# A change to a kernel

A Trainium2 kernel in raw Bass. Each change is traced through the code before it is run; then its result is given, and at the end why.

## The inputs

The reference program's inputs, by name, type and shape:

~~~text
x: float32 [8, 256, 1024]
ctx_4096: float32 [8, 256, 1024]
pos_BxS2: int32 [8, 256]
mask_BxSxS2_ik0: int32 [8, 256, 256]
L0_xattn_Wq: float32 [1024, 4096]
L0_xattn_Wk: float32 [1024, 1024]
L0_xattn_Wv: float32 [1024, 1024]
L0_xattn_Wo: float32 [4096, 1024]
L0_ffn_qweight: int32 [128, 1024]
L0_ffn_qzeros: int32 [8, 128]
L0_ffn_scales: float32 [8, 1024]
L0_ffn_bias: float32 [1024]
~~~

## The kernel

This version passes the check below. Parts that the changes do not touch are left out, as marked.

~~~python
from contextlib import ExitStack
import numpy as np
import concourse.bass as bass
from concourse import mybir
ALU = mybir.AluOpType
ACT = mybir.ActivationFunctionType
F32 = mybir.dt.float32
F32R = mybir.dt.float32r
I32 = mybir.dt.int32
U8 = mybir.dt.uint8
AX = mybir.AxisListType
P = 128
E = 1024
KT = E // P
B, S = 8, 256
H, KVH, D = 32, 8, 128
# ... lines 17 to 22 left out
NW = 512
# ... lines 24 to 31 left out
BITS = 4
NIB = 32 // BITS
# ... lines 34 to 42 left out
def rope_table():
    steps = np.arange(0, D, 2, dtype=np.float32) / np.float32(D)
    inv_freq = np.float32(1) / np.power(THETA, steps.astype(np.float64)).astype(np.float32)
    freqs = np.arange(MAX_POS, dtype=np.float32)[:, None] * inv_freq[None]
# ... lines 47 to 53 stand in the diff
    with ExitStack() as stack:
        def sem(name):
            return stack.enter_context(nc.semaphore(name))
        def dram(name, shape):
            return nc.dram_tensor(name, shape, F32, kind="Internal").ap()
        def sb(name, shape, dt):
            return stack.enter_context(nc.sbuf_tensor(name, shape, dt))
        identity = sb("identity", [P, P], F32)
        xring = [sb(f"xring{i}", [P, E], F32) for i in range(2)]
        wraw = [sb(f"wraw{i}", [P, E], F32) for i in range(2)]
        idx = sb("idx", [P, 2 * TT], I32)
        idx_neg = sb("idx_neg", [P, 2 * TT], I32)
# ... lines 66 to 72 left out
        ps = stack.enter_context(nc.psum_tensor("ps", [P, 8, NW], F32))
        with ExitStack() as early:
            def sb_ab(name, shape, dt):
                return early.enter_context(nc.sbuf_tensor(name, shape, dt))
# ... lines 77 to 81 left out
            scores = sb_ab("scores", [P, HB * 2 * NW], F32)
            probs = sb_ab("probs", [P, 2, 2, 2, S], F32)
            rope_tmp = sb_ab("rope_tmp", [P, 2, NW], F32)
# ... lines 85 to 88 left out
            ahead = [sb_ab(f"ahead{i}", [P, E], F32) for i in range(2)]
        with ExitStack() as late:
            def sb_c(name, shape, dt):
                return late.enter_context(nc.sbuf_tensor(name, shape, dt))
            a_parts = sb_c("a_parts", [P, 2, 2, E], F32R)
            b_parts = sb_c("b_parts", [P, 2, 2, NW], F32R)
            dense = sb_c("dense", [P, 4, E], F32)
            rows = sb_c("rows", [P, 16, E], F32)
            w_parts = sb_c("w_parts", [P, KT, 2, E], F32R)
# ... lines 98 to 103 stand in the diff
        xc_dram = dram("xc_scratch", [8, P, 2, CT])
        rope_dram = dram("rope_scratch", [HALVES, 2, P, 2, CT])
        left_dram = dram("left_scratch", [7, HALVES * PAIRS, P, 2, S])
        sq_dram = dram("sq_scratch", [4, P, 4, S])
        act_v = act_t[:, :].rearrange("p (l k t) -> p l k t", l=2, k=KT)
        wv_parts = q_t[:, :].rearrange("p (k l c) -> p k l c", k=KT, l=2)
# ... lines 110 to 115 left out
        score_v = scores[:, 0:2 * E].rearrange("p (r j n) -> p r j n", r=2, j=2)
        squares = [scores[:, i * E:(i + 1) * E] for i in range(2)]
        mask_add = scores[:, 2 * E:4 * E].rearrange("p (b n) -> p b n", b=HB)
        cring = [scores[:, i * E:(i + 1) * E].rearrange("p (k c) -> p k c", k=KT) for i in range(2)]
        cring_wv = [scores[:, i * E:(i + 1) * E].rearrange("p (a c) -> p a c", a=2) for i in range(2)]
        gathered = scores[:, 2 * E:4 * E].rearrange("p (t c) -> p t c", t=TT)
# ... lines 122 to 124 left out
        x_tile = [b.rearrange("p (k t) -> p k t", k=KT) for b in xbuf]
# ... lines 126 to 129 left out
        rope_half = [rope_tmp, s_buf[:, 0:2 * NW].rearrange("p (a n) -> p a n", a=2)]
        moments = [probs[:, :, :, :, :].rearrange("p a b c k -> p (a b c k)").rearrange("p (i t) -> p i t", i=2),
                   scores[:, 2 * E:4 * E].rearrange("p (i t) -> p i t", i=2)]
        moment_rows = o_buf[0:2 * TT, 0, 0, :, :].rearrange("t a k -> t (a k)").rearrange("t (i p) -> t i p", p=P)[:, 0:2, :]
        rope_q = o_buf[:, :, :, :, :].rearrange("p a b c k -> p a (b c k)").rearrange("p c (w t) -> p c w t", w=2)
        s_sums = s_buf[:, :].rearrange("p (o t) -> p o t", o=5)
# ... lines 136 to 141 stand in the diff
        ident_in, pos_in, mask_in = sem("ident_in"), sem("pos_in"), sem("mask_in")
        c_in = [sem(f"c_in{i}") for i in range(2)]
        wv_in = [sem(f"wv_in{i}") for i in range(4)]
# ... lines 145 to 154 left out
        dense_in, bias_in = sem("dense_in"), sem("bias_in")
# ... lines 156 to 159 left out
        o_stored, sums_stored = [sem(f"o_stored{i}") for i in range(2)], sem("sums_stored")
# ... lines 161 to 176 left out
        tail_turned, tail_hi, tail_lo = sem("tail_turned"), sem("tail_hi"), sem("tail_lo")
        av_done, o_copied, comb_done = sem("av_done"), sem("o_copied"), sem("comb_done")
        left_hi, left_lo = sem("left_hi"), sem("left_lo")
# ... lines 180 to 185 stand in the diff
        ffn_done, ffn_added, biased = sem("ffn_done"), sem("ffn_added"), sem("biased")
        block = stack.enter_context(nc.Block())
        def products(eng, dst, left, right, ks, first, last):
            for k in ks:
                lh, ll = left(k)
                rh, rl = right(k)
                eng.matmul(dst, lh, rh, start=(k == first), stop=False)
                eng.matmul(dst, lh, rl, start=False, stop=False)
                mm = eng.matmul(dst, ll, rh, start=False, stop=(k == last))
# ... lines 195 to 207 left out
        RIGHT_SUMS = {M1: ALU.add, M7: ALU.add, M4: ALU.subtract, M3: ALU.subtract, M6: ALU.add}
        EVEN, ODD = 0, 8
        M_TO = {M1: ((ODD, 1, ALU.add),),
                M7: ((EVEN, 0, ALU.add),),
                M4: ((EVEN, 0, ALU.add), (ODD, 0, ALU.add)),
                M5: ((EVEN, 0, ALU.subtract), (EVEN, 1, ALU.add)),
                M3: ((EVEN, 1, ALU.add), (ODD, 1, ALU.add)),
                M2: ((ODD, 0, ALU.add), (ODD, 1, ALU.subtract)),
                M6: ((ODD, 1, ALU.add),)}
        def spared(m):
            return len(M_TO[m]) == 2, sum(len(M_TO[i]) == 2 for i in range(m))
        def rights_in(s):
            n = s // 2 + 1
            return (n + min(n, PAIRS // 2)) * 16
        def sums_before(s):
# ... lines 223 to 229 stand in the diff
            def load_ring(item):
                if item >= 2:
                    sp.wait_ge(c_lo, item - 1)
                if C_WV1 <= item < C_H1:
                    sp.dma_start(cring_wv[item % 2], wv[1, item - C_WV1]).then_inc(c_in[item % 2], 16)
                elif item >= C_WV0:
                    sp.dma_start(cring_wv[item % 2], wv[0, item - C_WV0]).then_inc(c_in[item % 2], 16)
                else:
                    t = item if item < TT else item - C_H1 + TT
                    sp.dma_start(cring[item % 2], ctx_t[t]).then_inc(c_in[item % 2], 16)
# ... lines 240 to 247 left out
            def load_piece(i):
# ... lines 249 to 252 left out
                sp.dma_start(x_pair[i % 4], x_pieces[i]).then_inc(x_in[i % 4], 16)
# ... lines 254 to 256 left out
            def load_tile(t):
# ... lines 258 to 261 left out
                sp.dma_start(x_tile[t % 4], x_tiles[t]).then_inc(x_in[t % 4], 16)
# ... lines 263 to 270 left out
            for a in range(4):
                sp.dma_start(wv_raw[a], wv[0, a]).then_inc(wv_in[a], 16)
            load_ring(1)
            sp.dma_start(idx[:, :], pos).then_inc(pos_in, 16)
# ... lines 275 to 303 left out
            def load_moments(half):
                sp.dma_start(moments[half], mean_dram[:, half * HT:(half + 1) * HT].rearrange("i (a t) -> a i t", a=1)
                             .broadcast_to([P, 2, HT])).then_inc(moments_in[half], 16)
# ... lines 307 to 345 left out
            def load_v(g, b, half):
                cols = slice(g * D, (g + 1) * D) if isinstance(g, int) else bass.ds(g * D, D)
                sp.dma_start(v_parts[:, b, :, :, :].bitcast(F32),
                             v_dram[half * HB + b, :, :, :, cols]).then_inc(v_in[b], 16)
# ... lines 350 to 369 left out
            def store_outputs(q, hp, bb):
                sp.wait_ge(o_copied, q * 2 + 2)
                hold(sp)
                sp.dma_start(left_dram[A11, hp, :, bb, :], o_buf[:, bb, 0, 0, :]).then_inc(o_stored[bb], 16)
                sp.dma_start(left_dram[A22, hp, :, bb, :], o_buf[:, bb, 1, 1, :]).then_inc(o_stored[bb], 16)
            def store_sums(q, hp, bb):
                sp.wait_ge(comb_done, q + 1)
                hold(sp)
                sp.dma_start(left_dram[0:5, hp, :, bb, :].rearrange("o d t -> d o t"), s_sums).then_inc(sums_stored, 16)
# ... lines 379 to 427 left out
            def load_left(s):
                m, p = s // PAIRS, s % PAIRS
                if s < 2:
                    sp.wait_ge(x_lo, TT)
                    for i in range(2):
                        sp.wait_ge(o_stored[i], (17 + s) * 32)
                    sp.wait_ge(sums_stored, (34 + 2 * s) * 16)
# ... lines 435 to 439 left out
            def load_right(s):
# ... lines 441 to 447 left out
                if m == M1:
                    sp.dma_start(raw[:, 0:NW], wo[p, 0, :, 0:NW]).then_inc(right_in[s % 2], 16)
                    sp.dma_start(raw[:, NW:E], wo[p, 1, :, NW:E]).then_inc(right_in[s % 2], 16)
                elif m in (M7, M6):
                    sp.dma_start(raw[:, :], wo[p, 1 if m == M7 else 0]).then_inc(right_in[s % 2], 16)
                elif m == M4:
                    sp.dma_start(blocks, wo[p, :, :, 0:NW].rearrange("j d c -> d j c")).then_inc(right_in[s % 2], 16)
                elif m == M3:
                    sp.dma_start(blocks, wo[p, :, :, NW:E].rearrange("j d c -> d j c")).then_inc(right_in[s % 2], 16)
                elif m == M5:
                    sp.dma_start(raw[:, 0:NW], wo[p, 1, :, NW:E]).then_inc(right_in[s % 2], 16)
                else:
                    sp.dma_start(raw[:, 0:NW], wo[p, 0, :, 0:NW]).then_inc(right_in[s % 2], 16)
            attention(0, 0, first=True)
            with sp.Fori(1, 7) as G:
                attention(G, 0)
            attention(7, 0, switch=True)
# ... lines 465 to 470 stand in the diff
                    q = 62 + (s - 5) // 2
                    store_outputs(q, 31, q % 2)
                if s in (6, 9):
                    q = 62 + (s - 6) // 3
                    store_sums(q, 31, q % 2)
                if s < 20:
# ... lines 477 to 490 stand in the diff
            for r in range(16):
                if r < 15:
                    sp.wait_ge(ffn_added, 2 * r + 2)
                    sp.dma_start(o_rows[row_tile(r)], rows[:, r, :]).then_inc(out_stored, 16)
                else:
                    for n in range(2):
                        sp.wait_ge(ffn_added, 2 * r + n + 1)
                        sp.dma_start(o_rows[row_tile(r)][:, n * NW:(n + 1) * NW], rows[:, r, n * NW:(n + 1) * NW]
# ... lines 499 to 501 left out
        def _(pe):
# ... lines 503 to 521 left out
            def key_unit(k, head):
# ... lines 523 to 525 left out
                products(pe, kv_bank(k), lambda i: [wq_t[:, head % 2, i, l, :] for l in range(2)],
                         lambda i: [act_v[:, l, i, c * CT:(c + 1) * CT] for l in range(2)],
                         range(KT), 0, KT - 1).then_inc(kv_done, 1)
# ... lines 529 to 545 left out
            for t in range(TT):
                value_unit(V_H0_N1 + t, items=C_WV1 if t == 0 else None)
                if t == 2:
                    pe.wait_ge(ln_ready, 1)
                    pe.transpose(ps[0:2 * TT, BK_Q, 0:P], mean_var[:, :, 0], identity[:, :])
                    pe.transpose(ps[0:2 * TT, BK_Q, P:2 * P], inv_std[:, :], identity[:, :]).then_inc(moments_turned, 1)
# ... lines 552 to 641 left out
            for m, (j, c) in enumerate(TILES):
# ... lines 643 to 651 left out
                products(pe, ps[:, BK_Q + m % 2, :], lambda k: [wq_t[:, j, k, l, :] for l in range(2)],
                         lambda k: [act_v[:, l, k, c * CT:(c + 1) * CT] for l in range(2)],
                         range(KT), 0, KT - 1).then_inc(q_done, 1)
# ... lines 655 to 661 left out
            def block_step(m, p, s, slot):
# ... lines 663 to 667 left out
                for i in range(8):
                    if begins:
                        if m > 0:
                            pe.wait_ge(m_out, 8 * (m - 1) + i + 1)
# ... lines 672 to 679 left out
                    dst = ps[:, i, :]
# ... lines 681 to 693 left out
            def y_fill(f):
                r = f // 2
                pe.wait_ge(y_norm, r + 1)
                if f < 2:
                    pe.wait_ge(m_out, 48 + f + 1)
                else:
                    pe.wait_ge(y_lo, f - 1)
                for i in range(4):
                    k = 4 * (f % 2) + i
                    mm = pe.transpose(ps[:, f % 2, i * P:(i + 1) * P], xn[r % 4][:, k * P:(k + 1) * P], identity[:, :])
                mm.then_inc(y_done, 1)
# ... lines 705 to 710 stand in the diff
                    else:
# ... lines 712 to 719 stand in the diff
                dense(r)
                if r + 2 < 16:
                    y_fill(2 * (r + 2))
                    y_fill(2 * (r + 2) + 1)
        @block.scalar
        def _(act):
            def ring_hi(item):
                act.wait_ge(c_in[item % 2], (item // 2 + 1) * 16)
                if C_WV1 <= item < C_H1 or item >= C_WV0:
                    a = item - (C_WV1 if item < C_H1 else C_WV0)
                    act.wait_ge(kv_done, V_H0_N0 + TT if item < C_H1 else V_H1_N1 + TT)
                    act.activation(wv_parts[:, 2 * a:2 * a + 2, 0, :], cring_wv[item % 2], ACT.Copy).then_inc(c_hi, 1)
# ... lines 732 to 735 left out
                act.activation(act_v[:, 0, :, t * P:(t + 1) * P], cring[item % 2], ACT.Copy).then_inc(c_hi, 1)
            def head_hi(i, count, freed=None):
# ... lines 738 to 740 left out
                act.activation(wq_t[:, i % 2, :, 0, :], w_raw[i % 2], ACT.Copy).then_inc(w_hi, 1)
            def value_hi(k):
# ... lines 743 to 745 left out
                act.activation(kv_out[k % 4][:, 0, :], ps[:, BK_KV[k % 4], :], ACT.Copy).then_inc(kv_hi, 1)
            def store_unit(k):
                act.wait_ge(kv_lo, k + 1)
                src = kv_out[k % 4].bitcast(F32)
                if is_value(k):
# ... lines 751 to 753 left out
                    dst = v_dram[b, :, kt, :, n * NW:(n + 1) * NW]
                else:
                    half, u = (0, k - K_H0) if k < V_H0_N1 else (1, k - K_H1)
                    dst = k_dram[u // 2, half * 2 + u % 2]
                act.dma_start(dst, src).then_inc(kv_stored[k % 4], 16)
            def key_hi(k, count):
                act.wait_ge(k_sum, count)
                act.wait_ge(kv_stored[k % 4], stores_before(k))
                act.activation(kv_out[k % 4][:, 0, :], rope_half[k % 2][:, 0, :], ACT.Copy, scale=SCALE).then_inc(kv_hi, 1)
            def table_cos(f):
# ... lines 764 to 767 left out
                act.activation(rope[:, f % 4 // 2, 0, (f % 2) * 2 * P:(f % 2 + 1) * 2 * P].rearrange("p (t q) -> p t q", t=2),
                               ps[:, BK_T + f % 2, :].rearrange("p (t w q) -> p t w q", t=2, w=2)[:, :, 0, :],
                               ACT.Copy).then_inc(tb_cos, 1)
            def tile_hi(t):
                act.wait_ge(x_centred, 8 + t + 1)
                act.wait_ge(kv_done, V_H1_N0 + t + 1)
                act.activation(act_v[:, 0, :, t * P:(t + 1) * P], x_tile[t % 4], ACT.Copy).then_inc(x_hi, 1)
            def split_next(i):
                act.wait_ge(q_done, 62 + 2 * (i // 4))
                act.wait_ge(next_in[i], 16)
                act.activation(next_rows(i, 0), next_raw[i % 4], ACT.Copy).then_inc(next_hi, 1)
            ring_hi(0)
            for a in range(4):
                act.wait_ge(wv_in[a], 16)
                act.activation(wv_parts[:, 2 * a:2 * a + 2, 0, :], wv_raw[a], ACT.Copy).then_inc(wv_hi, 1)
# ... lines 783 to 825 left out
            def query_hi(tile, m, scored=None):
# ... lines 827 to 830 left out
                act.activation(q_parts[:, c, j, 0, :], rope_tmp[:, 0, :], ACT.Copy).then_inc(q_hi, 1)
            def exponents(G, u8):
                par = u8 % 2
                for j in range(2):
                    act.wait_ge(max_done, G * 16 + (2 * u8 + j + 1))
                    for qt in range(2):
                        e = act.activation(probs[:, par, j, qt, :], score_v[:, par, j, qt * S:(qt + 1) * S], ACT.Exp,
                                           bias=neg_max[:, par, j, qt:qt + 1], scale=-1.0,
# ... lines 839 to 848 left out
            def turned_hi(G, u8, first=False):
# ... lines 850 to 852 left out
                act.activation(probs_t[u8 % 2][:, 0, :, :, :].rearrange("p a k n -> p (a k n)"), pt_raw[:, u8 % 2, :],
                               ACT.Copy).then_inc(pt_hi, 1)
            def tail_high(u8):
                act.wait_ge(tail_turned, u8 - 3)
                act.wait_ge(av_done, TAIL + (u8 - 5))
                for kt in range(2):
                    bank = (BK_Q if u8 < 7 else BK_S[1]) + kt
                    act.activation(probs_t[u8 % 2][:, 0, :, kt, :], ps[:, bank, :].rearrange("p (a n) -> p a n", a=4),
                                   ACT.Copy).then_inc(tail_hi, 1)
            def step_hi(s):
# ... lines 863 to 867 left out
                act.activation(a_parts[:, s % 2, 0, :], xring[s % 2][:, :], ACT.Copy).then_inc(left_hi, 1)
# ... lines 869 to 872 left out
                act.activation(b_parts[:, s % 2, 0, :], wraw[s % 2][:, 0:NW], ACT.Copy).then_inc(right_hi, 1)
# ... lines 874 to 921 left out
            with act.Fori(1, 7) as G:
                attention(G)
            attention(7, switch=True)
# ... lines 925 to 937 stand in the diff
                for i in range(8):
                    if i < 7:
                        act.wait_ge(m_done, 7 * m + i + 1)
                    else:
                        act.wait_ge(step_done, (m + 1) * PAIRS)
                    act.activation(spare[:, i, :], ps[:, i, :], ACT.Copy).then_inc(m_spared, 1)
            for s in range(2, STEPS):
                step_hi(s)
                if s % PAIRS == 0:
# ... lines 947 to 953 stand in the diff
                    act.activation(ln_tmp[:, 1, 0:8], ln_tmp[:, 0, 0:8], ACT.Sqrt).then_inc(ln_root, 1)
            def dense_fill_hi(f):
# ... lines 956 to 959 left out
                else:
                    act.wait_ge(ffn_done, 2 * (r - 1))
                act.activation(x2t[r % 2][:, 0, k:k + 4, :], ps[:, f % 2, :].rearrange("p (k t) -> p k t", k=4),
                               ACT.Copy).then_inc(y_hi, 1)
# ... lines 964 to 969 left out
        def _(dve):
            chain = [0]
            def ring_lo(item):
                dve.wait_ge(c_hi, item + 1)
                if C_WV1 <= item < C_H1 or item >= C_WV0:
                    a = item - (C_WV1 if item < C_H1 else C_WV0)
                    dst, hi, src = (wv_parts[:, 2 * a:2 * a + 2, 1, :], wv_parts[:, 2 * a:2 * a + 2, 0, :],
                                    cring_wv[item % 2])
                else:
                    t = item % TT if item < TT else item - C_H1
                    dst, hi, src = (act_v[:, 1, :, t * P:(t + 1) * P], act_v[:, 0, :, t * P:(t + 1) * P],
                                    cring[item % 2])
                dve.tensor_tensor(dst, src, hi.bitcast(F32), ALU.subtract).then_inc(c_lo, 1)
            def head_lo(i):
                dve.wait_ge(w_hi, i + 1)
                dve.tensor_tensor(wq_t[:, i % 2, :, 1, :], w_raw[i % 2], wq_t[:, i % 2, :, 0, :].bitcast(F32),
                                  ALU.subtract).then_inc(w_lo, 1)
            def value_lo(k):
                dve.wait_ge(kv_hi, k + 1)
                dve.tensor_tensor(kv_out[k % 4][:, 1, :], ps[:, BK_KV[k % 4], :], kv_out[k % 4][:, 0, :].bitcast(F32),
                                  ALU.subtract).then_inc(kv_lo, 1)
            def rotate(tmp, bank, c, done):
                dve.tensor_tensor(tmp[:, 0, :], ps[:, bank, :], rope[:, c, 0, :], ALU.mult)
                dve.tensor_tensor(tmp[0:HD2, 1, :], ps[HD2:D, bank, :], rope[HD2:D, c, 1, :], ALU.mult)
                dve.tensor_tensor(tmp[HD2:D, 1, :], ps[0:HD2, bank, :], rope[0:HD2, c, 1, :],
                                  ALU.mult).then_inc(done, 1)
# ... lines 996 to 1006 left out
            def key_lo(k):
                dve.wait_ge(kv_hi, k + 1)
                dve.scalar_tensor_tensor(kv_out[k % 4][:, 1, :], rope_half[k % 2][:, 0, :], SCALE,
                                         kv_out[k % 4][:, 0, :].bitcast(F32), ALU.mult, ALU.subtract).then_inc(kv_lo, 1)
# ... lines 1011 to 1015 left out
            def inverse_std(which, first, n):
# ... lines 1017 to 1022 left out
                dve.tensor_scalar(ln_tmp[:, 0, tiles], mean_var[:, tiles, 1], EPS, None, ALU.add).then_inc(ln_var, 1)
# ... lines 1024 to 1027 left out
                dve.tensor_tensor(w, y, y, ALU.mult).then_inc(ln_chain, 1)
                dve.wait_ge(ln_chain, chain[0] + 2)
                dve.tensor_tensor(w, w, v, ALU.mult).then_inc(ln_chain, 1)
                dve.wait_ge(ln_chain, chain[0] + 3)
                dve.tensor_scalar(w, w, -0.5, 1.5, ALU.mult, ALU.add).then_inc(ln_chain, 1)
                dve.wait_ge(ln_chain, chain[0] + 4)
                dve.tensor_tensor(inv_std[:, tiles], y, w, ALU.mult).then_inc(ln_ready, 1)
# ... lines 1035 to 1039 left out
            def tile_lo(t):
                dve.wait_ge(x_hi, t + 1)
                dve.tensor_tensor(act_v[:, 1, :, t * P:(t + 1) * P], x_tile[t % 4],
                                  act_v[:, 0, :, t * P:(t + 1) * P].bitcast(F32), ALU.subtract).then_inc(x_lo, 1)
            def rest_of_next(i):
                dve.wait_ge(next_hi, i + 1)
                dve.tensor_tensor(next_rows(i, 1), next_raw[i % 4], next_rows(i, 0).bitcast(F32),
                                  ALU.subtract).then_inc(next_lo, 1)
# ... lines 1048 to 1052 left out
            for a in range(4):
                dve.wait_ge(wv_hi, a + 1)
                dve.tensor_tensor(wv_parts[:, 2 * a:2 * a + 2, 1, :], wv_raw[a],
                                  wv_parts[:, 2 * a:2 * a + 2, 0, :].bitcast(F32), ALU.subtract).then_inc(wv_lo, 1)
            ring_lo(1)
            dve.wait_ge(pos_in, 16)
            dve.tensor_scalar(idx_neg[:, :], idx[:, :], 0, MAX_POS, ALU.is_lt, ALU.mult).then_inc(idx_step, 1)
            dve.wait_ge(idx_step, 1)
            dve.tensor_tensor(idx[:, :], idx[:, :], idx_neg[:, :], ALU.add).then_inc(idx_step, 1)
# ... lines 1062 to 1118 left out
            def set_mask(b, half):
                dve.tensor_scalar(mask_add[:, b, :], mask8[:, half, b, :], 0, MASKED, ALU.is_equal, ALU.mult).then_inc(mask_set, 1)
# ... lines 1121 to 1138 left out
            def step_lo(s):
                dve.wait_ge(left_hi, s + 1)
                dve.tensor_tensor(a_parts[:, s % 2, 1, :], xring[s % 2][:, :], a_parts[:, s % 2, 0, :].bitcast(F32),
                                   ALU.subtract).then_inc(left_lo, 1)
# ... lines 1143 to 1148 left out
            def out_copy(G, u8, fresh=False):
                par, slot = u8 % 2, u8 // 2 % 2
                dve.wait_ge(av_done, G * UPG + (u8 + 1))
                if par == 0 and not fresh:
                    dve.wait_ge(o_stored[slot], G * 64 + u8 // 4 * 32)
                    dve.wait_ge(comb_done, G * 4 + (u8 // 2 - 1))
                dve.tensor_copy(o_buf[:, slot, par, :, :].rearrange("p j (q a i) -> p (j q) a i", q=2, a=4),
                                ps[:, BK_O + par, :].rearrange("p (a n i) -> p n a i", a=4, n=4)).then_inc(o_copied, 1)
            def next_head_lo(j, count):
                dve.wait_ge(w_hi, count)
                dve.tensor_tensor(wq_t[:, j, :, 1, :], w_raw[j], wq_t[:, j, :, 0, :].bitcast(F32),
                                  ALU.subtract).then_inc(w_lo, 1)
# ... lines 1161 to 1234 left out
            def product_out(m):
                two, before = spared(m)
                for i in range(8):
                    if two:
                        dve.wait_ge(m_spared, 8 * before + i + 1)
# ... lines 1240 to 1244 left out
                    dst = rows[:, base + i, n * NW:(n + 1) * NW]
                    if op == ALU.add:
                        dve.tensor_tensor(dst, ps[:, i, :], dst, ALU.add).then_inc(m_out, 1)
                    else:
                        dve.tensor_tensor(dst, dst, ps[:, i, :], ALU.subtract).then_inc(m_out, 1)
            def product_again(m, i):
# ... lines 1251 to 1274 stand in the diff
            for s in range(2, STEPS):
                if s % PAIRS == 1 and s > PAIRS:
                    m = s // PAIRS - 1
# ... lines 1278 to 1281 left out
                    product_out(m)
                step_lo(s)
                if s > PAIRS and 2 <= s % PAIRS < 6:
# ... lines 1285 to 1301 stand in the diff
                if s == 92:
                    inverse_std(1, 0, 8)
                if 94 <= s < 98:
                    y_normalize(s - 94)
            product_out(M6)
            def dense_fill_lo(f):
                r, k = f // 2, 4 * (f % 2)
                dve.wait_ge(y_hi, f + 1)
                dve.tensor_tensor(x2t[r % 2][:, 1, k:k + 4, :], ps[:, f % 2, :].rearrange("p (k t) -> p k t", k=4),
                                  x2t[r % 2][:, 0, k:k + 4, :].bitcast(F32), ALU.subtract).then_inc(y_lo, 1)
            for f in range(4):
                dense_fill_lo(f)
            for r in range(16):
                if 1 <= r < 4:
                    for t in range(5 + 3 * r, min(8 + 3 * r, 16)):
                        row_stats(t)
# ... lines 1318 to 1326 stand in the diff
                    dense_fill_lo(2 * (r + 2))
                    dense_fill_lo(2 * (r + 2) + 1)
                if r + 4 < 16:
                    y_normalize(r + 4)
        @block.gpsimd
        def _(pool):
            def gather(half):
                for t in range(TT):
                    i = half * TT + t
                    pool.indirect_dma_start(gathered[:, t, :], None, table,
                                            bass.IndirectOffsetOnAxis(ap=idx[:, i:i + 1], axis=0)).then_inc(table_in, 16)
            def rope_sum(tmp, wait, value, done):
                pool.wait_ge(wait, value)
                pool.tensor_tensor(tmp[:, 0, :], tmp[:, 0, :], tmp[:, 1, :], ALU.add).then_inc(done, 1)
# ... lines 1341 to 1352 left out
            def centre_piece(i):
# ... lines 1354 to 1356 left out
                pool.tensor_tensor(x_pair[i % 4], x_pair[i % 4], mean, ALU.subtract).then_inc(x_centred, 1)
            def centre_tile(t):
                pool.wait_ge(x_in[t % 4], (10 if t % 4 < 2 else 2) * 16 + (t // 4 + 1) * 16)
                mean = moments[0][:, 0, t * P:(t + 1) * P].rearrange("p (a t) -> p a t", a=1).broadcast_to([P, KT, P])
                pool.tensor_tensor(x_tile[t % 4], x_tile[t % 4], mean, ALU.subtract).then_inc(x_centred, 1)
# ... lines 1362 to 1377 left out
            def query_lo(tile, m):
                j, c = tile
                pool.wait_ge(q_hi, m + 1)
                pool.tensor_tensor(q_parts[:, c, j, 1, :], rope_tmp[:, 0, :], q_parts[:, c, j, 0, :].bitcast(F32),
                                   ALU.subtract).then_inc(q_lo, 1)
            def turned_lo(G, u8):
                pool.wait_ge(pt_hi, G * UPG + (u8 + 1))
                hi, lo = [probs_t[u8 % 2][:, l, :, :, :].rearrange("p a k n -> p (a k n)") for l in range(2)]
                pool.tensor_tensor(lo, pt_raw[:, u8 % 2, :], hi.bitcast(F32), ALU.subtract).then_inc(pt_lo, 1)
            def combine(q, slot, part, fresh=False):
                a11, a12, a21, a22 = [o_buf[:, slot, a, j, :] for a in range(2) for j in range(2)]
                if part == 0:
                    pool.wait_ge(o_copied, q * 2 + 2)
                    if not fresh:
                        pool.wait_ge(sums_stored, q * 16)
                    pool.tensor_tensor(s_sums[:, L_M1, :], a11, a22, ALU.add)
                    pool.tensor_tensor(s_sums[:, L_M7, :], a12, a22, ALU.subtract)
                else:
                    pool.tensor_tensor(s_sums[:, L_M5, :], a11, a12, ALU.add)
                    pool.tensor_tensor(s_sums[:, L_M2, :], a21, a22, ALU.add)
                    pool.tensor_tensor(s_sums[:, L_M6, :], a21, a11, ALU.subtract).then_inc(comb_done, 1)
            def step_lo(s):
                pool.wait_ge(right_hi, s + 1)
                pool.tensor_tensor(b_parts[:, s % 2, 1, :], wraw[s % 2][:, 0:NW], b_parts[:, s % 2, 0, :].bitcast(F32),
                                  ALU.subtract).then_inc(right_lo, 1)
            def right_summed(s):
# ... lines 1404 to 1410 left out
                pool.tensor_tensor(wraw[s % 2][:, 0:NW], one, two, RIGHT_SUMS[m]).then_inc(right_sum, 1)
# ... lines 1412 to 1440 left out
            for s in range(2, STEPS):
                step_lo(s)
                if s + 1 < STEPS:
                    right_summed(s + 1)
# ... lines 1445 to 1454 stand in the diff
    x = np.asarray(inputs["x"])
    tiles = x.reshape(HALVES * TT, P, KT, P)[:TT].transpose(0, 3, 2, 1)
    pieces = x.reshape(HALVES, 2, CT, KT // 2, 2, P)[1].transpose(0, 2, 4, 3, 1).reshape(KT, P, 2, CT)
    laid = {**inputs, "x_tiles": tiles, "x_pieces": pieces}
    a = {name: np.asarray(laid[name]) for name in _INS}
    a["ctx_4096"] = a["ctx_4096"].reshape(HALVES * TT, P, KT, P).transpose(0, 3, 2, 1)
    a["pos_BxS2"] = a["pos_BxS2"].reshape(HALVES * TT, P).T
    a["L0_xattn_Wq"] = a["L0_xattn_Wq"].reshape(KT, P, H, D).transpose(2, 1, 0, 3)
    a["L0_xattn_Wk"] = a["L0_xattn_Wk"].reshape(KT, P, KVH, D).transpose(2, 1, 0, 3)
    a["L0_xattn_Wv"] = a["L0_xattn_Wv"].reshape(KT // 2, 2, P, 2, NW).transpose(3, 0, 2, 1, 4)
    a["L0_xattn_Wo"] = a["L0_xattn_Wo"].reshape(PAIRS, 2, D, E)
    return a
def kernel(**inputs):
    import concourse.bacc as bacc
    from concourse.bass_utils import run_bass_kernel_spmd
    nc = bacc.Bacc("TRN2", target_bir_lowering=False, num_devices=1, dynamic_dma_scratch_size=8192)
# ... lines 1471 to 1476 stand in the diff
    build(nc, *args, out)
    result = run_bass_kernel_spmd(nc, [arrays], core_ids=[0])
    return result.results[0]["out"]
~~~

## The check

Each version is built for the chip and then run in the instruction-level simulator with its race detector on. The run must end, and the outputs must be finite and agree with the reference within bounds. A version can fail by a data race, a semaphore race, a deadlock, NaN or inf, wrong values, a read of memory that it has not written, or a refusal by the build. The simulator fills memory that was never written with NaN and refuses most reads of bytes that still belong to an earlier tile. The race detector takes semaphore waits and drains, with what follows from them, as order. Queue order serves between TensorE's matmuls and transposes, except in the row-tile case below; on another engine it does not order a compute instruction's write after an earlier compute instruction's read, whatever the distance. It also counts as data races, when nothing orders them, two engines on one PSUM bank and 32-partition quadrant, reads included; two matmuls from different row tiles of one tiling mode into one bank and quadrant; and two Pool instructions in which different Q7 cores both read or both write the same 16 partitions, the cores being counted from each operand's start partition. A wait on an engine's compute instruction covers its earlier compute instructions. Most reads of SBUF or PSUM bytes last written under another tensor's name are refused, padding included.

## Change 1, to the kernel above

~~~diff
--- before.py
+++ after.py
@@ -47,7 +47,8 @@
     cos = np.cos(freqs.astype(np.float64)).astype(np.float32)
     sin = np.sin(freqs.astype(np.float64)).astype(np.float32)
     return np.concatenate([cos, cos, sin, -sin], axis=1)
-def build(nc, x, ctx_t, x_tiles, x_pieces, pos, mask, wq, wk, wv, wo, qweight, qzeros, scales, bias, table, ident, out):
+def build(nc, x, ctx_t, x_tiles, x_pieces, pos, mask, wq, wk, wv, wo, qweight, qzeros, scales, bias, table, ident, shifts,
+          out):
     x_rows = x.rearrange("b s e -> (b s) e").rearrange("(r p) e -> r p e", p=P)
     o_rows = out.rearrange("b s e -> (b s) e").rearrange("(r p) e -> r p e", p=P)
     mask_rows = mask.rearrange("(h b) (q p) k -> h p b q k", p=P, b=HB)
@@ -98,6 +99,7 @@
             zero_words = sb_c("zero_words", [P, E // NIB], I32)
             bias_rows = sb_c("bias_rows", [P, E], F32)
             spare = sb_c("spare", [P, 8, NW], F32)
+            shift_col = sb_c("shift_col", [P, 1], I32)
         k_dram = dram("k_scratch", [KVH, B // 2, P, 2, CT])
         v_dram = dram("v_scratch", [B, P, 2, 2, KVH * D])
         mean_dram = dram("mean_scratch", [2, HALVES * HT])
@@ -136,6 +138,7 @@
         w_raw = [b[:, :].rearrange("p (k d) -> p k d", k=KT) for b in wraw]
         mask_i = o_buf[:, :, :, :, :].bitcast(I32).rearrange("p a b c k -> p a b c k")
         packed, scale_rows = dense[:, 0, :].bitcast(I32), dense[:, 1, :]
+        partial = [spare[:, i, :] for i in range(4)]
         zeros_f, w_full = dense[:, 2, :].bitcast(I32), dense[:, 3, :]
         xn = [dense[:, i, :] for i in range(4)]
         x2t = [a_parts[:, i, :, :].rearrange("p l (k t) -> p l k t", k=KT) for i in range(2)]
@@ -180,6 +183,8 @@
         right_sum, right_hi, right_lo = sem("right_sum"), sem("right_hi"), sem("right_lo")
         step_done, m_done, m_out = sem("step_done"), sem("m_done"), sem("m_out")
         m_spared, m_added = sem("m_spared"), sem("m_added")
+        x_done, x_scaled, x_added, shifts_in = sem("x_done"), sem("x_scaled"), sem("x_added"), sem("shifts_in")
+        scales_in = sem("scales_in")
         z_step, dq_step, wf_full, wf_hi, wf_lo = sem("z_step"), sem("dq_step"), sem("wf_full"), sem("wf_hi"), sem("wf_lo")
         y_norm, y_done, y_hi, y_lo = sem("y_norm"), sem("y_done"), sem("y_hi"), sem("y_lo")
         held = sem("held")
@@ -223,7 +228,9 @@
             m, p = s // PAIRS, s % PAIRS
             return sum(PAIRS for i in range(m) if i in RIGHT_SUMS) + (p if m in RIGHT_SUMS else 0)
         STEPS = 7 * PAIRS
-        DENSE_AT = (25, 28, 34, 37, 40, 43, 54, 57)
+        WHOLE = (0, 1)
+        SPLIT = tuple(g for g in range(KT) if g not in WHOLE)
+        DENSE_AT = (24, 28, 34, 38, 42, 54, 58, 70)
         @block.sync
         def _(sp):
             sp.dma_start(identity[:, :], ident).then_inc(ident_in, 16)
@@ -465,6 +472,24 @@
             with sp.Fori(8, 15) as G:
                 attention(G, 1)
             attention(15, 1, last=True)
+            def load_group(g):
+                if g == 0:
+                    sp.dma_start(shift_col[:, :], shifts).then_inc(shifts_in, 16)
+                else:
+                    sp.wait_ge(wf_full, g)
+                rows16 = P // KT
+                sp.dma_start(packed, qweight[g * rows16:(g + 1) * rows16, :].rearrange("r (a n) -> r a n", a=1)
+                             .broadcast_to([rows16, NIB, E])).then_inc(dense_in, 16)
+                sp.dma_start(zero_words[:, :], qzeros[g:g + 1, :].rearrange("g (a w) -> g a w", a=1)
+                             .broadcast_to([1, P, E // NIB])).then_inc(dense_in, 16)
+                if g not in WHOLE:
+                    sp.dma_start(scale_rows, scales[g:g + 1, :].rearrange("g (a n) -> g a n", a=1)
+                                 .broadcast_to([1, P, E])).then_inc(dense_in, 16)
+            def load_scales():
+                sp.wait_ge(wf_full, KT)
+                for j, g in enumerate(WHOLE):
+                    sp.dma_start(dense[:, j, :], scales[g:g + 1, :].rearrange("g (a n) -> g a n", a=1)
+                                 .broadcast_to([1, P, E])).then_inc(scales_in, 16)
             for s in range(4, STEPS):
                 load_step(s)
                 if s in (5, 7):
@@ -477,14 +502,11 @@
                     r = (s - 4 + 8) % 16
                     sp.dma_start(rows[:, r, :], x_rows[row_tile(r)]).then_inc(rows_in[r // 8], 16)
                 if s == 20:
-                    sp.dma_start(packed, qweight).then_inc(dense_in, 16)
-                if s == 21:
-                    sp.dma_start(scale_rows, scales.rearrange("r (a n) -> r a n", a=1).broadcast_to([KT, P // KT, E])
-                                 ).then_inc(dense_in, 16)
-                if s == 22:
-                    sp.dma_start(zero_words[:, :],
-                                 qzeros.rearrange("g (a w) -> g a w", a=1).broadcast_to([KT, P // KT, E // NIB])
-                                 ).then_inc(dense_in, 16)
+                    load_group(0)
+                if s - 3 in DENSE_AT[:-1]:
+                    load_group(DENSE_AT.index(s - 3) + 1)
+                if s - 3 == DENSE_AT[-1]:
+                    load_scales()
                 if s == 23:
                     sp.dma_start(bias_rows[:, :], bias.rearrange("(a n) -> a n", a=1).broadcast_to([P, E])
                                  ).then_inc(bias_in, 16)
@@ -705,6 +727,15 @@
             def dense(r):
                 pe.wait_ge(y_lo, 2 * r + 2)
                 for n in range(2):
+                    for j, g in enumerate(WHOLE):
+                        q = 4 * r + 2 * n + j
+                        if q < 2:
+                            pe.wait_ge(m_out, 48 + 6 + j + 1)
+                        else:
+                            pe.wait_ge(x_scaled, q - 1)
+                        dst, cols = ps[:, 6 + j, :], slice(n * NW, (n + 1) * NW)
+                        pe.matmul(dst, x2t[r % 2][:, 0, g, :], w_parts[:, g, 0, cols], start=True, stop=False)
+                        pe.matmul(dst, x2t[r % 2][:, 1, g, :], w_parts[:, g, 0, cols], start=False, stop=True).then_inc(x_done, 1)
                     bank = 2 + 2 * (r % 2) + n
                     if r < 2:
                         pe.wait_ge(m_out, 48 + bank + 1)
@@ -712,8 +743,9 @@
                         pe.wait_ge(ffn_added, 2 * (r - 2) + n + 1)
                     products(pe, ps[:, bank, :], lambda k: [x2t[r % 2][:, l, k, :] for l in range(2)],
                              lambda k: [w_parts[:, k, l, n * NW:(n + 1) * NW] for l in range(2)],
-                             range(KT), 0, KT - 1).then_inc(ffn_done, 1)
-            pe.wait_ge(wf_lo, KT)
+                             SPLIT, SPLIT[0], SPLIT[-1]).then_inc(ffn_done, 1)
+            pe.wait_ge(wf_full, KT)
+            pe.wait_ge(wf_lo, len(SPLIT))
             for f in range(4):
                 y_fill(f)
             for r in range(16):
@@ -925,13 +957,13 @@
             with act.Fori(8, 15) as G:
                 attention(G)
             attention(15, last=True)
-            def dense_hi(i):
-                if i == 0:
+            def dense_hi(g):
+                if g == SPLIT[0]:
                     for s in range(2):
                         act.wait_ge(o_stored[s], 32 * 32)
                     act.wait_ge(sums_stored, 64 * 16)
-                act.wait_ge(wf_full, i + 1)
-                act.activation(w_parts[:, i, 0, :], w_full, ACT.Copy).then_inc(wf_hi, 1)
+                act.wait_ge(wf_full, g + 1)
+                act.activation(w_parts[:, g, 0, :], w_full, ACT.Copy).then_inc(wf_hi, 1)
             def product_copied(m, n):
                 if n > 0:
                     act.wait_ge(m_added, 8 * n)
@@ -947,7 +979,7 @@
                     two, n = spared(s // PAIRS - 1)
                     if two:
                         product_copied(s // PAIRS - 1, n)
-                if s - 1 in DENSE_AT:
+                if s - 1 in DENSE_AT and DENSE_AT.index(s - 1) in SPLIT:
                     dense_hi(DENSE_AT.index(s - 1))
                 if s == 92:
                     act.wait_ge(ln_var, 2)
@@ -1251,24 +1283,51 @@
                 base, n, op = M_TO[m][1]
                 dst = rows[:, base + i, n * NW:(n + 1) * NW]
                 dve.tensor_tensor(dst, dst, spare[:, i, :], op).then_inc(m_added, 1)
-            def dense_full(i):
-                if i > 0:
-                    dve.wait_ge(wf_lo, i)
-                dve.tensor_scalar(w_full.bitcast(I32), packed, BITS * i, 2 ** BITS - 1, ALU.logical_shift_right,
+            def dense_full(g):
+                before = sum(i < g for i in SPLIT)
+                dve.wait_ge(dense_in, 48 * (g + 1) - 16 * sum(i <= g for i in WHOLE))
+                for i in range(NIB):
+                    dve.tensor_scalar(zeros_f.rearrange("p (w i) -> p w i", i=NIB)[:, :, i], zero_words[:, :],
+                                      BITS * i, 2 ** BITS - 1, ALU.logical_shift_right,
+                                      ALU.bitwise_and).then_inc(z_step, 1)
+                if before > 0:
+                    dve.wait_ge(wf_lo, before)
+                if g == 0:
+                    dve.wait_ge(shifts_in, 16)
+                dve.tensor_tensor(w_full.bitcast(I32), packed, shift_col[:, :].broadcast_to([P, E]),
+                                  ALU.logical_shift_right).then_inc(dq_step, 1)
+                dve.wait_ge(dq_step, 3 * g - sum(i < g for i in WHOLE) + 1)
+                dve.tensor_scalar(w_full.bitcast(I32), w_full.bitcast(I32), 2 ** BITS - 1, None,
                                   ALU.bitwise_and).then_inc(dq_step, 1)
-                dve.wait_ge(dq_step, 2 * i + 1)
-                dve.tensor_tensor(w_full, w_full.bitcast(I32), zeros_f, ALU.subtract).then_inc(dq_step, 1)
-                dve.wait_ge(dq_step, 2 * i + 2)
-                dve.tensor_tensor(w_full, w_full, scale_rows, ALU.mult).then_inc(wf_full, 1)
-            def dense_lo(i):
-                dve.wait_ge(wf_hi, i + 1)
-                dve.tensor_tensor(w_parts[:, i, 1, :], w_full, w_parts[:, i, 0, :].bitcast(F32),
+                dve.wait_ge(dq_step, 3 * g - sum(i < g for i in WHOLE) + 2)
+                dve.wait_ge(z_step, NIB * (g + 1))
+                if g in WHOLE:
+                    if g == WHOLE[0]:
+                        for i in range(2):
+                            dve.wait_ge(o_stored[i], 32 * 32)
+                        dve.wait_ge(sums_stored, 64 * 16)
+                    dve.tensor_tensor(w_parts[:, g, 0, :], w_full.bitcast(I32), zeros_f, ALU.subtract).then_inc(wf_full, 1)
+                else:
+                    dve.tensor_tensor(w_full, w_full.bitcast(I32), zeros_f, ALU.subtract).then_inc(dq_step, 1)
+                    dve.wait_ge(dq_step, 3 * g - sum(i < g for i in WHOLE) + 3)
+                    dve.tensor_tensor(w_full, w_full, scale_rows, ALU.mult).then_inc(wf_full, 1)
+            def dense_lo(g):
+                dve.wait_ge(wf_hi, sum(i <= g for i in SPLIT))
+                dve.tensor_tensor(w_parts[:, g, 1, :], w_full, w_parts[:, g, 0, :].bitcast(F32),
                                   ALU.subtract).then_inc(wf_lo, 1)
+            def scale_part(q):
+                dve.wait_ge(x_done, q + 1)
+                if q == 0:
+                    dve.wait_ge(scales_in, 32)
+                if q >= 4:
+                    dve.wait_ge(x_added, q - 3)
+                n, j = q // 2 % 2, q % 2
+                dve.tensor_tensor(partial[q % 4], ps[:, 6 + j, :], dense[:, j, n * NW:(n + 1) * NW],
+                                  ALU.mult).then_inc(x_scaled, 1)
             def y_normalize(r):
                 if r >= 4:
                     dve.wait_ge(y_done, 2 * (r - 4) + 2)
-                dve.tensor_scalar(xn[r % 4].rearrange("p (j r) -> p j r", j=NIB),
-                                  rows[:, r, :].rearrange("p (r j) -> p j r", j=NIB),
+                dve.tensor_scalar(xn[r % 4], rows[:, r, :],
                                   mean_var[:, r, 0:1], inv_std[:, r:r + 1], ALU.subtract, ALU.mult).then_inc(y_norm, 1)
             def row_stats(r):
                 tile_stats(r, rows[:, r, :])
@@ -1285,17 +1344,9 @@
                     if spared(s // PAIRS - 1)[0]:
                         for i in range(2):
                             product_again(s // PAIRS - 1, 2 * (s % PAIRS - 2) + i)
-                if s == 24:
-                    dve.wait_ge(dense_in, 48)
-                    for i in range(NIB):
-                        dve.tensor_scalar(zeros_f.rearrange("p (w i) -> p w i", i=NIB)[:, :, i], zero_words[:, :],
-                                          BITS * i, 2 ** BITS - 1, ALU.logical_shift_right,
-                                          ALU.bitwise_and).then_inc(z_step, 1)
-                if s == 25:
-                    dve.wait_ge(z_step, NIB)
                 if s in DENSE_AT:
                     dense_full(DENSE_AT.index(s))
-                if s - 1 in DENSE_AT:
+                if s - 1 in DENSE_AT and DENSE_AT.index(s - 1) in SPLIT:
                     dense_lo(DENSE_AT.index(s - 1))
                 if 82 <= s < 90:
                     row_stats(s - 82)
@@ -1318,9 +1369,10 @@
                 if r == 4:
                     inverse_std(2, 8, 8)
                 for n in range(2):
+                    for j in range(2):
+                        scale_part(4 * r + 2 * n + j)
                     dve.wait_ge(ffn_done, 2 * r + n + 1)
-                    if n == 0:
-                        dve.wait_ge(biased, r + 1)
+                    dve.wait_ge(x_added, 4 * r + 2 * n + 2)
                     dst = rows[:, r, n * NW:(n + 1) * NW]
                     dve.tensor_tensor(dst, ps[:, 2 + 2 * (r % 2) + n, :], dst, ALU.add).then_inc(ffn_added, 1)
                 if r + 2 < 16:
@@ -1445,10 +1497,26 @@
                 if s in (3, 4, 6, 7):
                     q = 62 + (s - 3) // 3
                     combine(q, q % 2, s % 3)
-            pool.wait_ge(bias_in, 16)
-            for r in range(16):
+            def add_bias(r):
                 pool.wait_ge(y_norm, r + 1)
                 pool.tensor_tensor(rows[:, r, :], rows[:, r, :], bias_rows[:, :], ALU.add).then_inc(biased, 1)
+            def add_part(q):
+                r, n = q // 4, q // 2 % 2
+                dst = rows[:, r, n * NW:(n + 1) * NW]
+                pool.wait_ge(x_scaled, q + 1)
+                pool.wait_ge(biased, r + 1)
+                if q % 2 == 1:
+                    pool.wait_ge(x_added, q)
+                pool.tensor_tensor(dst, dst, partial[q % 4], ALU.add).then_inc(x_added, 1)
+            pool.wait_ge(bias_in, 16)
+            add_bias(0)
+            for r in range(16):
+                for q in range(4 * r, 4 * r + 2):
+                    add_part(q)
+                if r + 1 < 16:
+                    add_bias(r + 1)
+                for q in range(4 * r + 2, 4 * r + 4):
+                    add_part(q)
 _INS = ["x", "ctx_4096", "x_tiles", "x_pieces", "pos_BxS2", "mask_BxSxS2_ik0", "L0_xattn_Wq", "L0_xattn_Wk", "L0_xattn_Wv",
         "L0_xattn_Wo", "L0_ffn_qweight", "L0_ffn_qzeros", "L0_ffn_scales", "L0_ffn_bias"]
 def laid_out(inputs):
@@ -1471,6 +1539,7 @@
     arrays = {f"in_{name}": np.ascontiguousarray(a) for name, a in laid_out(inputs).items()}
     arrays["in_rope_table"] = rope_table()
     arrays["in_identity"] = np.eye(P, dtype=np.float32)
+    arrays["in_shifts"] = (BITS * (np.arange(P) % NIB)).astype(np.int32)[:, None]
     args = [nc.dram_tensor(name, a.shape, mybir.dt.from_np(a.dtype), kind="ExternalInput").ap()
             for name, a in arrays.items()]
     out = nc.dram_tensor("out", (B, S, E), F32, kind="ExternalOutput").ap()
~~~

### Trace

1. The hunks, in order.
- `build` takes `shifts`.
- `shift_col` [P,1] I32 is a new late tensor.
- `partial` names `spare[:, 0..3, :]`. The neighbouring line `xn = [dense[:, i, :] for i in range(4)]` is kept.
- New semaphores: `x_done`, `x_scaled`, `x_added`, `shifts_in`, `scales_in`.
- `WHOLE`=(0,1), `SPLIT`=(2..7), and a new `DENSE_AT`.
- SP: `load_group` and `load_scales` replace three loads.
- PE: `dense` gains partial products in banks 6 and 7, and `products` runs over `SPLIT`.
- ACT: `dense_hi` runs only for split groups.
- DVE: `dense_full` is per group, `scale_part` is new, `y_normalize` loses its permutation, and the `s == 24` and `s == 25` blocks go.
- Pool: `add_bias` and `add_part`.
- Host: `in_shifts`.

2. Do the shapes of the group loads fit? `packed` takes 16 rows, each repeated 8 times: 128 partitions by 1024. Partition p holds word row p//8, and `shifts` gives 4*(p%8), so partition p is input row 128g+p. `y_normalize` now writes natural order and the transposes keep it. The layout agrees. `shift_col` is I32 beside I32 `packed`, broadcast along the free dimension. It is loaded with group 0, and `dense_full(0)` waits `shifts_in` 16.

3. Do the `dense_in` counts close? Group 0 brings 32, and the wait is 48-16=32. Group 1 brings 32 more, and the wait is 96-32=64. Group 2 brings 48, total 112, and the wait is 144-32=112. Group 7 waits 384-32=352, and the total is 64+6*48=352. Each wait is for everything issued so far, because `load_group(g)` first waits `wf_full` g, whose producer follows the previous `dense_in` wait.

4. Does DVE overwrite `zeros_f` or `w_full` while its own earlier read is open? Queue order does not cover a write after a read. For g=1, `dense_in` 64 follows SP's `wf_full` 1, which is incremented by the group 0 subtract that reads both. The chain closes it. For g=3, `wf_lo` 1 also covers `dense_lo(2)`. The refill of `packed` waits the same `wf_full`, later than the shift that read it.

5. The `dq_step` values: groups 0 and 1 add 2 each. Group 0 waits 1 and 2. Group 1 waits 3 and 4. Group 2 waits 3*2-2+1=5, then 6, then 7. Group 7 waits 20, 21 and 22, with 4+5*3=19 before it. These are exact. `z_step` waits 8(g+1), also exact. `wf_hi` for g=2 is 1 and for g=7 is 6. PE waits `wf_full` 8 and `wf_lo` 6.

6. Can the pacing stall? SP issues group 1 at s=27 after `wf_full` 1, which DVE makes at s=24, and DVE needs it at s=28. The final group is loaded at s=61 for use at s=70. `load_scales` comes at s=73 and waits `wf_full` 8, made at s=70. Each demand points backwards, so no cycle appears. The body of `load_step` is partly left out.

7. PE banks 6 and 7. q=0 waits `m_out` 55 and q=1 waits 56, so `product_out(M6)` has left them. q=2 waits `x_scaled` 1, the evacuation of q=0. q=63 waits 62, the evacuation of q=61. `start=True` in each begins a two-matmul group, and no other group is open in that bank. `y_fill` uses banks 0 and 1, and `products` uses banks 2 to 5. This closes.

8. Is `partial` safe against the last `product_again`? That one reads `spare` on DVE during the M6 steps. `scale_part(0)` waits `x_done` 1, which follows `m_out` 55 from a later DVE instruction, so the reads are covered. Reuse: q=4 waits `x_added` 1, so `add_part(0)` has finished; q=63 waits 60, which is `add_part(59)`.

9. `rows` between Pool and DVE. `add_part(0)` waits `biased` 1 and `x_scaled` 1; `add_part(1)` waits `x_added` 1; DVE's addition waits `x_added` 2. For r=15, n=1 the wait is 64, the total. Pool's `add_bias(r+1)` needs `y_norm` r+2, and for r=3 that is 5, made by DVE after row 0. No cycle.

10. Where do the scales of the whole groups live? `load_scales` writes `dense[:, j, :]` for j=0,1 with `.then_inc(scales_in, 16)`. `scale_part` reads `dense[:, j, n * NW:(n + 1) * NW]`. But `xn[0]` and `xn[1]` are `dense[:, 0, :]` and `dense[:, 1, :]`. Who else writes those bytes between load and read? DVE runs `y_normalize(s - 94)` at s=94 to 97, and `y_normalize(0)` writes `xn[0]`, all of `dense[:, 0, :]`; `y_normalize(1)` writes `dense[:, 1, :]`. Both come after the load is issued at s=73 and before `scale_part(0)`.

11. Is that write ordered after the scale DMA? `y_normalize` has a wait only for r>=4, on `y_done`. The sole printed wait on `scales_in` is in `scale_part` at q=0, after the writes. Could another wait imply it? SP's later loads signal other semaphores, and the waits on those are left out of the print. SP itself never waits `scales_in` in the printed lines. No printed wait orders the DMA write with DVE's write of `dense[:, 0, :]`, so there are likely two unordered writes to the same bytes. Twenty steps apart in time is not an order for the detector.

12. Even if the DMA lands early, `scale_part(0)` multiplies by the normalized activations of row 0 instead of the group scales. `y_normalize(4)` rewrites the slot again, before `scale_part(16)`. Finite wrong values would follow at the end, should the race go unreported.

13. Step 10 holds on the layout lines shown: `dense` is [P,4,E] with all four quarters used by `xn`, and no hunk moves either name. The unordered pair exists on every schedule and is met at s=94, long before an output is compared. The wrong scaling is also certain but shows only in the comparison. The counts, banks and shapes elsewhere close. The forecast is a data race on `dense[:, 0, :]` between the scale load and `y_normalize(0)`, with wrong values as the second possibility.

Verdict before the run: it fails with a data race (chance of passing: 3 in 100).

### Result

The version failed with a data race.

~~~text
RaceCondition: Single-core race (core 0)
READ(dense) without proper synchronization with prior op WRITE(dense) which is DVE instruction #2503, but this READ is only synchronized with DVE instructions through #2499.
Prior Instruction I-12174 : DVE TensorScalarPtr wait:S[y_done]>=2 out=[dt.float32@dense_set:[[4096, 128], [1, 1024]]] in=[dt.float32@rows_set+4096:[[16384, 128], [1, 1024]], dt.float32@mean_var_set+8:[[32, 128], [1, 1]], dt.float32@inv_std_set+4:[[16, 128], [1, 1]]] op0=AluOpType.subtract reverse0=False op1=AluOpType.mult reverse1=False apply_transpose=False is_tensor_scalar_addr=False is_scalar_tensor_tensor=False is_tensor_tensor_scan=False negate_second_output=False  update:S[y_norm]++1
Current Instruction I-12183 : DVE TensorTensor wait:S[x_added]>=1 out=[dt.float32@spare_set:[[4096, 128], [1, 512]]] in=[dt.float32@ps_set+3072:[[4096, 128], [1, 512]], dt.float32@dense_set:[[4096, 128], [1, 512]]] op=AluOpType.mult  update:S[x_scaled]++1
~~~

## Trying a fix

Steps 10 and 12 found the shared bytes. I-12174, waiting `y_done` 2, is `y_normalize(4)`, DVE #2503; I-12183, waiting `x_added` 1, is `scale_part(4)`, synchronized only through #2499. The scales need storage outside `xn`: the last four quarters of `spare` fit after `m_added` 32.

~~~diff
--- before.py
+++ after.py
@@ -140,4 +140,5 @@
         packed, scale_rows = dense[:, 0, :].bitcast(I32), dense[:, 1, :]
         partial = [spare[:, i, :] for i in range(4)]
+        whole_scales = [spare[:, 4 + 2 * j:6 + 2 * j, :].rearrange("p a n -> p (a n)") for j in range(2)]
         zeros_f, w_full = dense[:, 2, :].bitcast(I32), dense[:, 3, :]
         xn = [dense[:, i, :] for i in range(4)]
@@ -487,7 +488,7 @@
                                  .broadcast_to([1, P, E])).then_inc(dense_in, 16)
             def load_scales():
-                sp.wait_ge(wf_full, KT)
+                sp.wait_ge(m_added, 8 * spared(M6)[1])
                 for j, g in enumerate(WHOLE):
-                    sp.dma_start(dense[:, j, :], scales[g:g + 1, :].rearrange("g (a n) -> g a n", a=1)
+                    sp.dma_start(whole_scales[j], scales[g:g + 1, :].rearrange("g (a n) -> g a n", a=1)
                                  .broadcast_to([1, P, E])).then_inc(scales_in, 16)
             for s in range(4, STEPS):
@@ -506,9 +507,8 @@
                 if s - 3 in DENSE_AT[:-1]:
                     load_group(DENSE_AT.index(s - 3) + 1)
-                if s - 3 == DENSE_AT[-1]:
-                    load_scales()
                 if s == 23:
                     sp.dma_start(bias_rows[:, :], bias.rearrange("(a n) -> a n", a=1).broadcast_to([P, E])
                                  ).then_inc(bias_in, 16)
+            load_scales()
             for r in range(16):
                 if r < 15:
@@ -1323,5 +1323,5 @@
                     dve.wait_ge(x_added, q - 3)
                 n, j = q // 2 % 2, q % 2
-                dve.tensor_tensor(partial[q % 4], ps[:, 6 + j, :], dense[:, j, n * NW:(n + 1) * NW],
+                dve.tensor_tensor(partial[q % 4], ps[:, 6 + j, :], spare[:, 4 + 2 * j + n, :],
                                   ALU.mult).then_inc(x_scaled, 1)
             def y_normalize(r):
~~~

The two 1024-column scale rows fill `spare[:, 4:8, :]` exactly, beside `partial`. Four products use `spare`, eight additions each, so `m_added` 32 covers its last reads and, through them, the ACT writes. The load stands after SP's step loop, so it blocks no step load, and `scales_in` 32 guards every scale read. No space is added. The risk is a left-out use of `spare`, or wrong values that the race hid. Chance of passing: 85 in 100.

The patched version passed the check.

The pass confirms that moving the scales off `xn` removes the reported race and gives values within bounds; the patched version was not run on a chip. The patch cures the fault and keeps the change, giving up only the scale load's early place at s=73, inside the step loop. The phrase "the last four quarters of `spare`" above is false: they are the last four of its eight slots. No other printed place needs mending.

## Why change 1 failed

The deciding rule, from the message and the check: a DVE read needs a wait or an explicit drain that covers DVE's own earlier write. The Trainium skill's VectorE page says that the pipeline flush after each DVE op does not make this safe. In the original kernel `scale_rows` was last read before `y_normalize` began. The aliasing alone gives wrong scaling on a chip (not run).

The trace in hindsight. Step 10 decided it, and it holds: the scales and `xn` share `dense`. The pair that the trace forecast is not the reported one.

Step 12, "`y_normalize(4)` rewrites the slot again, before `scale_part(16)`": it first comes before `scale_part(4)`, and that is the reported pair.

Step 13, "The unordered pair exists on every schedule and is met at s=94", and its forecast of the scale load against `y_normalize(0)`: the run went past s=94 and stopped at `scale_part(4)`. Step 11 rested on the printed lines, while part of SP's `load_step` is left out.

The wrong values of step 12 were not seen, since the failing version stopped at the race. The patched version has neither fault. Its pass supports the counts of steps 3 to 9 in the simulator, except what step 6 says of `load_scales`, whose place and wait the patch changed.

To carry over. When a change stores data in a reused buffer until a later phase, list every alias of those bytes and every write between load and last read, including the same engine's later writes in the loop, and find what orders each (a wait, a drain, or what follows from them). Where an engine's write replaces the data before that engine's own last read of it, no wait helps, and the data needs other bytes or a second load, or the write a place after that read.
